# A change to a kernel

A Trainium2 kernel in raw Bass. Each change is traced through the code before it is run; then its result is given, and at the end why.

## The inputs

From the reference program:

~~~python
kernel_name = 'mk_gnn_preln_d2_gnn_r8_99d4df'
~~~

The reference program's inputs, by name, type and shape:

~~~text
x: float32 [6250, 256]
src: int32 [206250]
dst: int32 [206250]
edge_type_8: int32 [206250]
L0_gnn_weight: float32 [8, 256, 256]
L0_gnn_bias: float32 [256]
L1_gnn_W: float32 [256, 256]
L1_gnn_b: float32 [256]
~~~

## The kernel

This version passes the check below. Parts that the changes do not touch are left out, as marked.

~~~python
import concourse.bass as bass
from concourse import mybir
from contextlib import ExitStack
P = 128
LOT = 3
WIN = 16
HALF = 64
LOTS = 11
SUB = 8
SPAN = 4
PAIR = 2
PAD_DST = 30000.0
PAD_NEXT = 31000.0
FAR = 64.0
# ... lines 15 to 21 stand in the diff
HALVES = 2
RING0 = 7
HOTS = 5
AHEAD = 4
LOT_BANKS = 2
LOTS_PER_BANK = 2
NHOT = 8
WRAP = 3
# ... lines 30 to 35 stand in the diff
PACE = 3.85
FIRST_WIN = 13
NOUT = 4
PROJECT_AT = (3, 7)
WIDE = 8
WIDEN_AHEAD = 2
class Dims:
    def __init__(self, n, e, d, rel):
        self.n, self.e, self.d, self.rel = n, e, d, rel
        self.nb = d // P
        self.cps = LOT * LOTS
        self.chunks = -(-e // P)
        self.segs = -(-self.chunks // self.cps)
        self.tiles = -(-(n + HALF) // P)
        self.kt = -(-(self.segs + 1) * LOTS // P)
        self.ncol = self.kt * P * LOT
        self.cols = self.segs * self.cps + LOT
        self.nw = P // SUB
        self.nsub = self.tiles * self.nw
        self.sets = -(-self.nsub // P)
# ... lines 56 to 58 left out
        assert ends[-1] == self.tiles
# ... lines 60 to 64 left out
def program(nc, x, src, dst, etype, w0, b0, w1, b1, out):
    f32, bf16, i32, i16 = mybir.dt.float32, mybir.dt.bfloat16, mybir.dt.int32, mybir.dt.int16
    ALU, ACT, AX = mybir.AluOpType, mybir.ActivationFunctionType, mybir.AxisListType
    D = Dims(x.shape[0], src.shape[0], x.shape[1], w0.shape[0])
    N, E, DF, R, NB, KT, T = D.n, D.e, D.d, D.rel, D.nb, D.kt, D.tiles
# ... lines 70 to 79 left out
    with whole:
        def sb(name, shape, dt, ctx=whole):
            return ctx.enter_context(nc.sbuf_tensor(name, shape, dt))
        def sem(name, ctx=whole):
            return ctx.enter_context(nc.semaphore(name))
        ident = sb("ident", [P, P], f32)
        identb = sb("identb", [P, P], bf16)
        ones = sb("ones", [P, P], bf16)
        iota = sb("iota", [P, R * WIN], bf16)
        iota4 = sb("iota4", [P, P, SPAN], bf16)
        LE = LOT * P
# ... lines 91 to 100 left out
        ps_slot = whole.enter_context(nc.psum_tensor("ps_slot", [P, 6, 512], f32))
        ps_proj = whole.enter_context(nc.psum_tensor("ps_proj", [P, 512], f32))
        ps_aux = whole.enter_context(nc.psum_tensor("ps_aux", [P, 512], f32))
        with ExitStack() as pro:
# ... lines 105 to 121 left out
            KC = KT * LOT
# ... lines 123 to 128 left out
            wst = sb("wst", [P, D.nsub], f32, pro)
# ... lines 130 to 137 left out
            below = sb("below", [P, KC, D.nsub], bf16, pro)
# ... lines 139 to 145 left out
            assert full == KT - 1
# ... lines 147 to 152 left out
            def _(eng):
                eng.wait_ge(S["memx"], 2)
                eng.dma_start(xres[HALF:P, 0, :], x[0:HALF, :]).then_inc(s_x[0], 16)
                for li, (a, b) in enumerate(XL):
# ... lines 157 to 163 left out
                def compare_ends():
# ... lines 165 to 167 left out
                    for i in range(2):
                        eng.dma_start(ends_d[i, 0:D.ncol].rearrange("(k p q) -> p k q", p=P, q=LOT),
                                      ends[:, i, :].rearrange("p (k q) -> p k q", q=LOT)).then_inc(S["endw"], 16)
                    eng.wait_ge(S["endw"], 48)
                    for i, (r, o) in enumerate(((1, 0), (0, 1))):
# ... lines 173 to 179 left out
                for li, (a, b) in enumerate(XL):
# ... lines 181 to 191 left out
            def _(eng):
# ... lines 193 to 211 left out
                def root(li):
                    a, b = XL[li]
                    eng.wait_ge(S["agg"], li + 1)
                    eng.activation(rs[:, a:b], mv[:, a:b, 1], ACT.Sqrt, bias=eps[:, :]).then_inc(S["sd"], 1)
                def first(li):
                    eng.wait_ge(S["nbias"], li + 1)
                    a, b = XL[li]
                    for t in range(a, b):
                        last = eng.activation(xres[:, t, :], xres[:, t, :], ACT.Relu, scale=rs[:, t:t + 1], bias=nb[:, t:t + 1])
                    last.then_inc(S["h32"], 1)
                def copy_weights(r):
                    eng.wait_ge(S["wtp"], r + 1)
                    eng.activation(w0t[:, r, :, :].rearrange("p b o -> p (b o)"), ps_slot[:, (n_edge + r) % 6, 0:NB * DF], ACT.Copy).then_inc(S["wcp"], 1)
                def copy_keys(i):
# ... lines 226 to 228 left out
                    m = min(P, D.cols // LOT - k * P)
                    eng.activation(dest[:, k * LE:k * LE + m * LOT].rearrange("p (l q) -> p q l", q=LOT),
                                   ps_slot[:, i % 6, 0:LE].rearrange("p (q l) -> p q l", q=LOT)[:, :, 0:m], ACT.Copy).then_inc(S["acp"], 1)
# ... lines 232 to 249 left out
            def _(eng):
# ... lines 251 to 256 left out
                eng.iota(chunk_id[:, :], [[P, KT]], base=0, channel_multiplier=1).then_inc(S["const"], 1)
                eng.memset(ident[:, :], 0.0).then_inc(S["cnst0"], 1)
                eng.memset(identb[:, :], 0.0).then_inc(S["cnst0"], 1)
                eng.wait_ge(S["cnst0"], 2)
                for m in (ident, identb):
                    eng.affine_select(out=m[:, :], in_=m[:, :], compare_op=ALU.not_equal, fill=1.0, base=0,
                                      pattern=[[-1, P]], channel_multiplier=1).then_inc(S["const"], 1)
                eng.iota(iota[:, :], [[1, R * WIN]], base=0, channel_multiplier=0,
                         allow_small_or_imprecise_dtypes=True).then_inc(S["const"], 1)
                eng.iota(iota4[:, :, :], [[1, P], [0, SPAN]], base=-HALF, channel_multiplier=0,
# ... lines 267 to 272 left out
                eng.iota(startp[:, :, :], [[SUB * P, D.sets], [1, SUB + 1]], base=-HALF, channel_multiplier=SUB,
                         allow_small_or_imprecise_dtypes=True).then_inc(S["const"], 1)
                eng.memset(padf[:, :], PAD_DST).then_inc(S["padf"], 1)
                eng.iota(wst[:, :], [[SUB, D.nsub]], base=-HALF, channel_multiplier=0,
# ... lines 277 to 287 left out
            def _(eng):
# ... lines 289 to 295 left out
                def edge_ends():
# ... lines 297 to 304 left out
                    chunks = ef[3][:, :, :].rearrange("p k (q j) -> p (k q) j", q=LOT)
# ... lines 306 to 308 left out
                def edge_offsets():
                    step(eng.tensor_reduce(base, ends[:, 0, :].rearrange("p (k q) -> p k q", q=LOT), AX.X, ALU.min))
# ... lines 311 to 313 left out
                def edge_keys():
                    bc = small[:, 1, :].unsqueeze(2).to_broadcast([P, KT, LE])
# ... lines 316 to 319 left out
                def stats(li):
# ... lines 321 to 323 left out
                    for t in range(a, b):
                        last = eng.bn_stats(st6[:, t, :], xres[:, t, :])
                    last.then_inc(S["stat"], 1)
                    eng.wait_ge(S["stat"], li + 1)
                    for t in range(a, b):
                        last = eng.bn_aggr(mv[:, t, :], st6[:, t, :])
                    last.then_inc(S["agg"], 1)
# ... lines 331 to 340 left out
                def copy_starts():
                    eng.wait_ge(S["etp"], n_edge)
                    eng.tensor_copy(relT[:, :], ps_slot[0:KT, (n_edge - 1) % 6, 0:P]).then_inc(S["ecp"], 1)
# ... lines 344 to 408 left out
                for b in range(D.sets):
                    m = min(P, D.nsub - b * P)
                    eng.tensor_scalar(firstx[0:m, b:b + 1], ps_proj[0:m, b:b + 1], float(P), None, ALU.mult).then_inc(S["subc"], 1)
            @block.tensor
            def _(eng):
# ... lines 414 to 416 left out
                for a in (0, 1):
                    for k in range(KT):
                        if ahead(n - 5):
                            eng.wait_ge(S["acp"], n - 5)
                        for q in range(LOT):
                            last = eng.transpose(ps_slot[:, n % 6, q * P:(q + 1) * P], ef[a][:, k, q * P:(q + 1) * P], ident[:, :])
                        last.then_inc(S["etp"], 1)
# ... lines 424 to 426 left out
                eng.transpose(ps_slot[0:KT, n % 6, 0:P], small[:, 2, :], ident[:, :]).then_inc(S["etp"], 1)
# ... lines 428 to 430 left out
                for b in range(D.sets):
                    m = min(P, D.nsub - b * P)
                    for i in range(KC):
                        last = eng.matmul(ps_proj[0:m, b:b + 1], below[:, i, b * P:b * P + m], one_w[:, :], start=(i == 0), stop=(i == KC - 1))
                last.then_inc(S["subp"], 1)
                eng.wait_ge(S["ld_w"], 16)
                for r in range(R):
# ... lines 438 to 443 left out
                    for ib in range(NB):
                        for ob in range(NB):
                            last = eng.transpose(ps_slot[:, (n + r) % 6, ib * DF + ob * P:ib * DF + (ob + 1) * P],
                                                 wld[:, r, ob, ib * P:(ib + 1) * P], ident[:, :])
                    last.then_inc(S["wtp"], 1)
# ... lines 449 to 451 left out
        def shared(layer):
            return dict(table=(table0, table1_any)[layer], table1=table1_any, out=out, idxT=idxT, ident=ident,
                        w0t=w0t, w1=w1, b1=b1, bias0=bias0, dinv=dinv, ps_slot=ps_slot, ps_proj=ps_proj,
                        ps_aux=ps_aux, x=x, src=src, dst=dst, etype=etype, x1_d=x1_d)
        inside = nc.values_load(n_inside[0:1, 0:1], min_val=0, max_val=E)
        with nc.If(inside == E):
            both_layers(nc, D, dict(table0=table0, table1=table1, x=x, x1_d=x1_d, out=out, idxT=idxT, key=keyT,
                                    records=records, firstx=firstx, startp=startp, offr=offr, iota=iota, iota4=iota4, ident=ident,
                                    identb=identb, ones=ones, w0t=w0t, w1=w1, b1=b1, bias0=bias0,
                                    dinv=dinv, ps_slot=ps_slot, ps_proj=ps_proj, ps_aux=ps_aux))
# ... lines 462 to 464 left out
def finishing(nc, D, layer, V, ctx, path):
# ... lines 466 to 468 left out
    R = D.rel if first else 1
    NB, DF, DF3, T = D.nb, D.d, 3 * D.d, D.tiles
    xres, ps_proj, dinv = V.get("xres"), V["ps_proj"], V["dinv"]
    def sb(name, shape, dt):
        return ctx.enter_context(nc.sbuf_tensor(f"{name}_{path}{layer}", shape, dt))
    def sem(name):
        return ctx.enter_context(nc.semaphore(f"{path}{layer}_{name}"))
# ... lines 476 to 494 left out
    def tile_io(eng, t, n=None):
# ... lines 496 to 518 left out
    def finish_act(eng, t):
# ... lines 520 to 524 left out
        eng.activation(h32[:, :], x1[:, :], ACT.Relu, scale=ab[:, 0:1], bias=ab[:, 1:2]).then_inc(E["h32"], 1)
# ... lines 526 to 531 left out
    def finish_dve(eng, t, n=None):
# ... lines 533 to 559 left out
        else:
            scale(eng, t, n)
            leaky(eng, n)
            residual(eng, n)
    def scale(eng, t, n):
# ... lines 565 to 576 left out
    def project(eng, t, part, act_share=True):
# ... lines 578 to 583 left out
        if first:
            if part == 0:
                eng.matmul(ps_proj[:, 0:DF], V["onef"][:, :], V["bias0"][:, :], start=True, stop=False)
            for r in range(part * R // 2, (part + 1) * R // 2):
                for b in range(NB):
                    last = eng.matmul(ps_proj[:, 0:DF], tile_in[:, b, r, :], V["w0t"][:, r, b, :], start=False,
                                      stop=(r == R - 1 and b == NB - 1))
        else:
            last = eng.matmul(ps_proj[:, 0:DF], tile_in[:, part, 0, :], V["w1s"][:, part, :],
                              start=(part == 0), stop=(part == 1))
        if part == 1:
            last.then_inc(s_proj, 1)
    return dict(tile_in=tile_in, hs=hs, E=E, s_proj=s_proj, s_x1=s_x1, s_cpv=s_cpv, s_cpa=s_cpa, s_mark=s_mark,
                tile_io=tile_io, finish_act=finish_act, finish_dve=finish_dve, scale=scale, leaky=leaky, residual=residual, project=project)
class Plan:
# ... lines 599 to 623 stand in the diff
        stored = [end * LOTS + 18 for _, end in D.batch]
        stored[-1] = self.nlot + SEAM
        self.units, self.stash, self.pieces = [], [], {}
        todo = {(g, b) for g in range(D.groups) for b in range(D.batches)}
        started = set()
        self.moved = None
        pe, n, half = 0.0, 0, 0
        while todo or half or n < self.tail:
            pe = max(pe, n * PACE)
            if n < self.nlot:
                pe += 1.3 + 0.28 * len(self.win.get(n - LEAD, ())) + (3.45 if n >= LOTS and n % LOTS in PROJECT_AT else 0.0)
            elif n == self.nlot:
                pe += 14.0
            limit = (n + 1) * PACE + (3.0 if n < self.nlot else 0.0)
            while (half or todo) and pe + 1.2 <= limit and len(self.pieces.get(n, ())) < (2 if n < self.tail else 4):
                if n < self.counts_end and (n in self.pieces or n - 1 in self.pieces):
                    break
                if not half:
# ... lines 642 to 647 left out
                    if not self.stash or self.stash[-1][0] != u[1]:
                        self.stash.append((u[1], n, len(self.units)))
                    self.units.append((u[0], u[1], u[0] not in started, len(self.stash) - 1))
                    started.add(u[0])
                self.pieces.setdefault(n, []).append((len(self.units) - 1, half))
                half = 1 - half
                pe += 0.1 + 0.45 * BATCHES[self.units[-1][1]]
                if not half and self.moved is None and len(self.units) == EARLY_GROUPS * FIRST_BATCHES:
# ... lines 656 to 659 left out
        for m in sorted(self.pieces):
            for u, half in self.pieces[m]:
                self.first_slot.setdefault(u, m)
                self.last_slot[u] = m
        self.group_done = {g: max(i for i, u in enumerate(self.units) if u[0] == g) for g in range(D.groups)}
        ready = sorted((max(self.last_slot[self.group_done[g]] + 1, self.tail + 2), t)
                       for g, (a, end) in enumerate(D.group) for t in range(a, end))
        order = [u for n in sorted(self.pieces) for u in self.pieces[n]]
        early = sum(len(self.pieces[n]) for n in self.pieces if n < self.counts_end)
        self.bank = [0 if i < early else (i - early) % 4 for i in range(len(order))]
        self.before = [max([j for j in range(i) if self.bank[j] == self.bank[i]], default=None) for i in range(len(order))]
        self.fin, slot, here = {}, self.tail, 0
        self.order = [t for _, t in ready]
        for k, (r, t) in enumerate(ready):
# ... lines 674 to 677 left out
            self.fin.setdefault(slot, []).append(k)
            here += 1
        self.slots = max(max(self.fin), self.work) + 3
        self.place_widening(D)
        self.place_counts()
    def place_widening(self, D):
        self.wide = [(u, t) for u, x in enumerate(self.units) for t in range(BATCHES[x[1]])]
        self.wide_first, self.used_first = [], []
        for u, x in enumerate(self.units):
            m = BATCHES[x[1]]
            self.wide_first.append(self.wide_first[-1] + BATCHES[self.units[u - 1][1]] if u else 0)
            self.used_first.append(self.used_first[-1] + BATCHES[self.units[u - 1][1]] - 1 if u else 0)
        self.widen = {}
        slot = 0
        for i, (u, t) in enumerate(self.wide):
            free = self.last_slot[self.wide[i - WIDE][0]] if i >= WIDE else 0
            slot = max(slot, free, self.first_slot[u] - WIDEN_AHEAD)
            self.widen.setdefault(slot, []).append(i)
    def place_counts(self):
        self.count_buf, self.count_before, self.count_turn = [], [], []
        last = {}
        turns = [0] * 4
        for u in range(len(self.units)):
            n = self.first_slot[u]
            allowed = 1 if n < self.counts_end + 4 else 2 if n < self.nlot + 4 else 4
            buf = min(range(allowed), key=lambda i: last.get(i, -1))
            self.count_buf.append(buf)
            self.count_before.append(last.get(buf))
            turns[buf] += 1
            self.count_turn.append(turns[buf])
            last[buf] = u
    def choose(self, D, n, todo, counted, stored):
        def fits(g, b):
            if self.moved is None:
                return g < EARLY_GROUPS and b < FIRST_BATCHES
# ... lines 713 to 719 left out
        return min(ready, key=lambda u: (u[1] != now, u[1], u[0]))
def both_layers(nc, D, V):
# ... lines 722 to 727 left out
    W = R * WIN
    LIM = 2 * P - WIN
    MW = T * PAIR
# ... lines 731 to 734 left out
    PL = Plan(D)
    idxT, iota, iota4, ident, identb, dinv, ps_slot, ps_proj, ps_aux = (
        V[k] for k in ("idxT", "iota", "iota4", "ident", "identb", "dinv", "ps_slot", "ps_proj", "ps_aux"))
# ... lines 738 to 741 left out
    dense_bank = (ps_aux[:, :], ps_slot[:, COUNT_BANK + 3, :], ps_slot[:, COUNT_BANK + 2, :], ps_slot[:, COUNT_BANK + 1, :])
    close_bank = (ps_slot[:, 0, 0:DF], ps_slot[:, 1, 0:DF], ps_slot[:, 2, 0:DF], ps_proj[:, 0:DF])
    NCLOSE = len(close_bank)
    with ExitStack() as ctx:
        def sb(name, shape, dt):
            return ctx.enter_context(nc.sbuf_tensor(f"{name}_f", shape, dt))
        def sem(name):
            return ctx.enter_context(nc.semaphore(f"f_{name}"))
        acc = sb("acc", [P, NQ, (WRAP + 1) * P], f32)
        rows = sb("rows", [P, RING0 * LOT * DF], f32)
        rows0 = rows[:, :].rearrange("p (k c d) -> p k c d", c=LOT, d=DF)
        onehot = sb("onehot", [P, HOTS, LOT, W], f32)
        gap = sb("gap", [P, 2, LOT, W], bf16)
# ... lines 755 to 761 left out
        iota_m = sb("iota_m", [P, MW], bf16)
# ... lines 763 to 773 left out
        key_e = keys[:, 3 * SPAN * P:7 * SPAN * P].rearrange("p (a w s q) -> p a w s q", a=2, s=SPAN, q=2)
        lo_e = keys[:, 7 * SPAN * P:9 * SPAN * P].rearrange("p (a w s) -> p a w s", a=2, s=SPAN)
        bias3 = sb("bias3", [3, DF], bf16)
        hots = sb("hots", [P, NHOT * SPAN * (MW + P)], bf16)
        hot_m = hots[:, 0:NHOT * SPAN * MW].rearrange("p (a s m) -> p a s m", s=SPAN, m=MW)
        hot_lo = hots[:, NHOT * SPAN * MW:].rearrange("p (a l s) -> p a l s", l=P, s=SPAN)
# ... lines 780 to 785 left out
        sums_e = sb("sums_e", [P, NB, EARLY_GROUPS * GC], f32)
        acc_flat = acc[:, :, :].rearrange("p q w -> p (q w)")
        HC = (EARLY_GROUPS - STAGED_GROUPS) * GC + T * P - 2 * EARLY_GROUPS * GC
        sums_l = staging[:, :, :, :].rearrange("p a t w -> p (a t w)").bitcast(f32)[:, 0:NB * STAGED_GROUPS * GC].rearrange("p (b c) -> p b c", b=NB)
        sums_h = hots[:, 0:2 * NB * HC].bitcast(f32).rearrange("p (b c) -> p b c", b=NB)
        xin, zz, yy, hh = (acc_flat[:, a * DF:b * DF].rearrange("p (a d) -> p a d", d=DF)
                           for a, b in ((0, NOUT), (NOUT, 2 * NOUT), (2 * NOUT, 2 * NOUT + 4), (2 * NOUT + 4, 2 * NOUT + 8)))
        OWN = 2 * NOUT + 8
        w1s = acc_flat[:, OWN * DF:(OWN + 2) * DF].rearrange("p (b d) -> p b d", d=DF)
        bias1 = acc_flat[:, (OWN + 2) * DF:(OWN + 3) * DF]
        spare = acc_flat[:, (OWN + 3) * DF:(OWN + 3) * DF + UNIT].bitcast(bf16)
        abufs = (abuf[:, :], keys[:, 0:UNIT], spare[:, 0:UNIT], spare[:, UNIT:2 * UNIT])
        xlast = keys[:, UNIT:UNIT + 2 * DF].bitcast(f32)
# ... lines 799 to 804 stand in the diff
        bias_r = [hs[0:1, 1, 0:DF], hs[0:1, 1, DF:2 * DF]]
        s_iota = sem("iota")
        s_nt = sem("numbers_turned")
        s_nr = sem("number_rows")
        s_np = sem("numbers_in_psum")
        s_bp = sem("bias_pieces")
        s_b3 = sem("bias_moved")
# ... lines 812 to 817 stand in the diff
        s_pe = sem("lot_summed")
        s_acc = sem("lot_added")
        s_ring = sem("acc_ring")
        s_proj = sem("projected")
        s_look = [sem(f"looked{i}") for i in range(2)]
        s_less = sem("less")
        s_off = sem("offsets")
        s_rec = sem("records")
        s_hi = sem("key_parts")
        s_kw = sem("keys")
        s_tp = sem("keys_turned")
        s_ke = sem("keys_copied")
        s_hot = sem("hot")
        s_cnt = sem("counted")
# ... lines 832 to 857 left out
            if s == 0:
                return 0
            return ring_ops(s) + (1 if s % WRAP == 0 else 0)
        def block_of(t):
            return (t % WRAP) * P
        FILLS = -(-LOTS // LOTS_PER_BANK)
        def fill_of(n):
            s, j = divmod(n, LOTS)
            return s * FILLS + j // LOTS_PER_BANK
        def lots_until(f):
            s, i = divmod(f, FILLS)
            return s * LOTS + min((i + 1) * LOTS_PER_BANK, LOTS)
        def lot_part(n):
            a = (n % LOTS) % LOTS_PER_BANK * NQ * WIN
            return ps_slot[:, fill_of(n) % LOT_BANKS, a:a + NQ * WIN]
        def look_of(t):
            return t * D.nw // P
        def parts_of(t):
            return 1 if t in (0, T - 1) else 2
        def counts_stored(g):
            end = D.group[g][1]
            parts = 16 * sum(parts_of(t) for t in range(end))
            return [(s_cw[i], parts) for i in range(2)] + [(s_co[i], 16 * end) for i in range(2)]
        def tiles_stored(t):
            return ((t + 2) // 2, (t + 1) // 2)
        def x_home(t):
            return xlast if t == T - 1 else xt[:, t % 2, :]
        def counts_of(u):
            g, b = PL.units[u][0:2]
            h = (D.group[g][1] - D.group[g][0]) * HALVES
# ... lines 888 to 892 left out
        def count_bank(w):
            return ps_slot[:, COUNT_BANK + w % NCOUNT, :]
# ... lines 895 to 913 left out
        def chain_slots(t):
            base = (t + 1) * LOTS + 9 if t < T - 2 else PL.nlot + 1 + 2 * (t - (T - 2))
# ... lines 916 to 922 left out
        def _(eng):
            eng.iota(iota_m[:, :], [[int(FAR), PAIR], [1, T]], base=0, channel_multiplier=0,
                     allow_small_or_imprecise_dtypes=True).then_inc(s_iota, 1)
            def look(b):
# ... lines 927 to 930 left out
            def fetch(b):
# ... lines 932 to 935 left out
            for n in range(PL.nlot):
                if n in PL.look:
                    look(PL.look[n])
                if n in PL.fetch:
                    fetch(PL.fetch[n])
                k = n % RING0
                if n >= RING0:
                    eng.wait_ge(s_pe, n - RING0 + 1)
                for c in range(LOT):
                    eng.indirect_dma_start(rows0[:, k, c, :], None, V["table0"],
                                           bass.IndirectOffsetOnAxis(ap=idxT[:, n * LOT + c:n * LOT + c + 1], axis=0)).then_inc(s_rows[k], 16)
# ... lines 947 to 953 left out
        def _(eng):
# ... lines 955 to 979 left out
            def load_counts(u):
# ... lines 981 to 984 left out
                elif PL.count_buf[u] == 1:
                    eng.wait_ge(s_cnt, D.nsub)
# ... lines 987 to 996 left out
            def move_back():
# ... lines 998 to 1001 left out
                eng.wait_ge(s_cnt, D.nsub)
                eng.dma_start(sums_h[:, :, 0:(EARLY_GROUPS - STAGED_GROUPS) * GC], sums_d[:, :, STAGED_GROUPS * GC:EARLY_GROUPS * GC]).then_inc(s_back, 16)
            def load_second():
# ... lines 1005 to 1007 left out
                eng.dma_start(bias1, V["b1"].rearrange("(o d) -> o d", o=1).to_broadcast([P, DF])).then_inc(s_w1, 16)
# ... lines 1009 to 1018 left out
            def windows_of(b):
                return min(P, D.nsub - b * P), b * (P // D.nw)
# ... lines 1021 to 1042 left out
            for n in range(PL.slots + 4):
                if n < PL.nlot and n % LOTS == (5 if n >= 2 * LOTS else 0):
                    load_x(n // LOTS)
                if n == PL.nlot - 1:
                    load_x(T - 1)
                if n in PL.degree_out:
                    degrees_out(PL.degree_out[n])
                if n in PL.degree_in:
                    degrees_in(PL.degree_in[n])
# ... lines 1052 to 1063 left out
                if n == PL.counts_end:
# ... lines 1065 to 1067 left out
                for k in PL.fin.get(n + 1, ()):
# ... lines 1069 to 1076 left out
        def _(eng):
            def wrap(s):
                eng.wait_ge(s_acc, s * LOTS)
                eng.activation(acc[:, :, 0:P], acc[:, :, WRAP * P:(WRAP + 1) * P], ACT.Copy).then_inc(s_ring, 1)
            def clear(a, done):
                eng.activation(acc[:, :, a:a + P], ident[:, :].unsqueeze(1).to_broadcast([P, NQ, P]), ACT.Copy, scale=0.0).then_inc(done, 1)
            def clear_tile(t):
                eng.wait_ge(s_proj, t + 1)
                clear(block_of(t), s_ring)
            def evacuate(w):
                h = w // HSUB
                if w % HSUB == 0 and h >= 2:
                    eng.wait_ge(s_cw[h % 2], 16 * sum(parts_of(t) for t in range(h // HALVES)))
                    eng.wait_ge(s_own, h - 1)
                eng.wait_ge(s_cnt, w + 1)
                eng.activation(staging[:, h % 2, :, (w % HSUB) * SUB:(w % HSUB + 1) * SUB],
# ... lines 1093 to 1099 stand in the diff
                               keys.unsqueeze(3).to_broadcast([P, SPAN, P, 2]), ACT.Copy).then_inc(s_ke, 1)
                eng.activation(lo_e[:, b % 2, :, :].rearrange("p w s -> p s w"), lows, ACT.Copy).then_inc(s_ke, 1)
            def own_columns(h):
                t = h // HALVES
                return t * HW, (t + 1) * HW
            def store_others(h):
                a, b = own_columns(h)
                flat = staging[:, h % 2, :, :].rearrange("p t w -> p (t w)")
                eng.wait_ge(s_ev, (h + 1) * HSUB)
                if a > 0:
                    eng.dma_start(counts_d[h, :, 0:a], flat[:, 0:a]).then_inc(s_cw[h % 2], 16)
                if b < T * HW:
                    eng.dma_start(counts_d[h, :, b:T * HW], flat[:, b:T * HW]).then_inc(s_cw[h % 2], 16)
# ... lines 1113 to 1119 left out
            def stage_b(t):
                eng.wait_ge(E["ab"], t + 1)
                if t >= 2:
                    eng.wait_ge(s_st[t % 2], 32 * (t // 2))
                eng.activation(hs[:, t % 2, DF:DF2], x_home(t), ACT.Relu, scale=ab[:, 0:1], bias=ab[:, 1:2]).then_inc(E["h32"], 1)
                eng.wait_ge(E["h32"], t + 1)
                eng.activation(hs[:, t % 2, 0:DF].bitcast(f32r), hs[:, t % 2, DF:DF2], ACT.Copy).then_inc(E["hi"], 1)
            def widen(i):
                u, t = PL.wide[i]
                if i >= WIDE:
                    v, q = PL.wide[i - WIDE]
                    if q == BATCHES[PL.units[v][1]] - 1:
                        eng.wait_ge(s_dn, piece_no(v, 1) + 1)
                    else:
                        eng.wait_ge(s_used, PL.used_first[v] + q + 1)
                eng.wait_ge(s_ab[PL.count_buf[u]], 16 * PL.count_turn[u])
# ... lines 1136 to 1166 stand in the diff
                for w in PL.win.get(n - LEAD - 2, ()):
                    if w % HSUB == HSUB - 1:
                        store_own(w // HSUB)
                for w in PL.win.get(n - LEAD, ()):
                    evacuate(w)
                s, j = divmod(n, LOTS)
                if n < PL.nlot and s > 0:
                    if j == 0 and s % WRAP == 0:
                        wrap(s)
                    if j == 2 and s % WRAP == 0:
                        eng.wait_ge(s_ring, ring_before(s))
                        clear(WRAP * P, s_ring)
                    if j == 10 and (s - 1) % WRAP:
                        clear_tile(s - 1)
# ... lines 1181 to 1184 left out
                for w in PL.win.get(n - LEAD, ()):
                    if w % HSUB == HSUB - 1:
                        store_others(w // HSUB)
                for i in PL.widen.get(n, ()):
                    widen(i)
        @block.vector
        def _(eng):
# ... lines 1192 to 1196 left out
            def accumulate(n, off):
                s, j = divmod(n, LOTS)
                eng.wait_ge(s_pe, lots_until(fill_of(n)))
# ... lines 1200 to 1208 left out
                win = acc[:, :, a:a + 2 * P][:, :, bass.ds(off[j], WIN)]
                part = lot_part(n).rearrange("p (q w) -> p q w", w=WIN)
                eng.tensor_tensor(win, part, win, ALU.add).then_inc(s_acc, 1)
# ... lines 1212 to 1254 left out
                    if b >= 2:
                        eng.wait_ge(s_do[b - 2], 16)
                    eng.tensor_tensor(degrees[:, b % 2, :], n_less[:, 1:SUB + 1], n_less[:, 0:SUB], ALU.subtract).then_inc(s_deg, 1)
            def window_keys(b, step):
                if step == 0:
                    eng.wait_ge(s_rec, 16 * SPAN * (b + 1))
                    if b > 0:
                        eng.wait_ge(s_tp, b)
                    eng.tensor_scalar(hi_i[:, :, :], rec2[:, :, :, 1], HALF - (P - 1) / 2.0, 1.0 / P, ALU.add, ALU.mult).then_inc(s_hi, 1)
                    for i in range(SPAN):
                        last = eng.tensor_scalar(key_w[:, i, :], rec2[:, i, :, 0], V["startp"][:, b, PAIR * i:PAIR * i + 1], FAR, ALU.subtract, ALU.mult)
                    last.then_inc(s_hi, 1)
                else:
# ... lines 1268 to 1285 stand in the diff
                    eng.wait_ge(s_co[h % 2], 16 * (h // 2))
                t, d = h // HALVES, (h % HALVES) * HW
                eng.tensor_tensor(own[:, h % 2, :], staging[:, h % 2, t, :], identb[:, d:d + HW], ALU.add).then_inc(s_own, 1)
            def add_dense(u, half):
                i = piece_no(u, half)
                first = PL.units[u][2]
                g = PL.units[u][0]
                home, a, n = group_columns(g, u >= PL.moved)
                eng.wait_ge(s_dn, i + 1)
                if first and EARLY_GROUPS <= g < 2 * EARLY_GROUPS:
                    eng.wait_ge(s_away, 16)
                if first and g >= 2 * EARLY_GROUPS:
                    eng.wait_ge(s_cnt, D.nsub)
# ... lines 1299 to 1316 left out
                eng.wait_ge(s_y, k + 1)
                if k >= 4:
                    eng.wait_ge(s_z, k - 3)
                eng.scalar_tensor_tensor(hh[:, k % 4, :], yy[:, k % 4, :], 0.2, yy[:, k % 4, :], ALU.mult, ALU.max).then_inc(s_lk, 1)
            eng.memset(xt[:, :, :], 0.0).then_inc(E["x0"], 1)
            eng.tensor_copy(bias_w[:, 0, :], V["bias0"][:, :]).then_inc(s_bp, 1)
            eng.wait_ge(s_bp, 1)
            eng.tensor_tensor(bias_r[0], V["bias0"][:, :], bias_w[:, 0, :], ALU.subtract).then_inc(s_bp, 1)
            eng.wait_ge(s_bp, 2)
            eng.tensor_copy(bias_w[:, 1, :], bias_r[0]).then_inc(s_bp, 1)
            eng.wait_ge(s_bp, 3)
            eng.tensor_tensor(bias_r[1], bias_r[0], bias_w[:, 1, :], ALU.subtract).then_inc(s_bp, 1)
# ... lines 1329 to 1334 stand in the diff
                ended = n - 1
                if 0 <= ended < PL.nlot and ended + 1 == lots_until(fill_of(ended)):
                    for lot in range(lots_added, ended + 1):
                        s, j = divmod(lot, LOTS)
                        if j == 0:
# ... lines 1340 to 1345 stand in the diff
                    stage_a(STAGE_A[n])
                if n in STAGE_B:
                    stage_b(STAGE_B[n])
                if n in STAGE_C:
                    stage_c(STAGE_C[n])
                if n == PL.counts_end + 1:
                    eng.wait_ge(s_cnt, D.nsub)
                    eng.memset(xlast, 0.0).then_inc(E["x0"], 1)
                for w in PL.win.get(n - LEAD - 1, ()):
                    if w % HSUB == HSUB - 1:
                        add_own(w // HSUB)
                if n in PL.count_at:
# ... lines 1358 to 1365 stand in the diff
        def _(eng):
            def sum_lot(n):
# ... lines 1368 to 1374 stand in the diff
                for b in range(NB):
                    for c in range(LOT):
                        last = eng.matmul(o[:, b * W:(b + 1) * W], rows0[:, k, c, b * P:(b + 1) * P], onehot[:, n % HOTS, c, :],
                                          start=(c == 0), stop=(c == LOT - 1))
                last.then_inc(s_pe, 1)
            def project(t, part):
                a = block_of(t)
                if part == 0:
                    eng.wait_ge(s_acc, min(t + 1, SEGS) * LOTS)
                    if t > 0:
                        eng.wait_ge(E["x1"], t)
                    eng.wait_ge(s_b3, 16)
                    eng.matmul(ps_proj[:, 0:DF], V["ones"][0:3, :], bias3[:, :], start=True, stop=False)
                for r in range(part * R // 2, (part + 1) * R // 2):
                    for b in range(NB):
                        last = eng.matmul(ps_proj[:, 0:DF], acc[:, b * R + r, a:a + P], V["w0t"][:, r, b, :], start=False,
                                          stop=(r == R - 1 and b == NB - 1))
# ... lines 1392 to 1398 stand in the diff
                    eng.wait_ge(s_ke, 2 * (turn_of[w] + 1))
                o = count_bank(w)
                for j in range(SPAN):
                    last = eng.matmul(o[:, j * MW:(j + 1) * MW], hot_lo[:, w % NHOT, :, j], hot_m[:, w % NHOT, j, :], start=True, stop=True)
                last.then_inc(s_cnt, 1)
            def turn_keys(b):
                eng.wait_ge(s_kw, 2 * (b + 1))
                if PL.turn_win[b] >= NCOUNT:
                    eng.wait_ge(s_ev, PL.turn_win[b] - NCOUNT + 1)
                for k, of in enumerate((key_w, lo_w)):
                    for i in range(SPAN):
                        last = eng.transpose(turned(b)[:, (k * SPAN + i) * P:(k * SPAN + i + 1) * P], of[:, i, :], identb[:, :])
                last.then_inc(s_tp, 1)
            def dense(u, half):
# ... lines 1413 to 1420 left out
                elif PL.bank[i]:
                    eng.wait_ge(s_ev, D.nsub)
                for t in range(m):
# ... lines 1424 to 1426 left out
                    for p in range(2):
                        last = eng.matmul(o, stash[:, k % 2, t, p * DF + half * P:p * DF + (half + 1) * P].bitcast(f32r), wide_of(w, u),
                                          start=(t == 0 and p == 0), stop=(t == m - 1 and p == 1))
                    if half == 1 and t < m - 1:
                        last.then_inc(s_used, 1)
                last.then_inc(s_dn, 1)
            def project1(k):
# ... lines 1434 to 1436 left out
                if k >= NCLOSE:
                    eng.wait_ge(s_y, k - NCLOSE + 1)
                else:
                    eng.wait_ge(s_acc, PL.nlot)
                    eng.wait_ge(E["x1"], T)
                    eng.wait_ge(s_w1, 32)
                o = close_bank[k % NCLOSE]
                for b in range(NB):
                    last = eng.matmul(o, home[:, b, a:a + P], w1s[:, b, :], start=(b == 0), stop=(b == NB - 1))
                last.then_inc(s_pj, 1)
            def turn_numbers():
                for i in range(SPAN):
# ... lines 1449 to 1454 stand in the diff
                eng.transpose(m_numbers, number_rows[0:MW, SPAN * P:(SPAN + 1) * P], identb[0:MW, 0:MW]).then_inc(s_np, 1)
            turn_numbers()
            for n in range(PL.slots):
                if n < PL.nlot:
                    sum_lot(n)
                if n < PL.nlot and n >= LOTS and n % LOTS in PROJECT_AT:
                    project(n // LOTS - 1, PROJECT_AT.index(n % LOTS))
                for t in (T - 2, T - 1):
                    if n == PL.nlot + 2 * (t - (T - 2)):
                        project(t, 0)
                        project(t, 1)
                for w in PL.win.get(n - LEAD, ()):
                    count(w)
                if n in PL.turn_at:
                    turn_keys(PL.turn_at[n])
                for u, half in PL.pieces.get(n, ()):
                    dense(u, half)
                for k in PL.fin.get(n, ()):
                    project1(k)
def aggregate_any(nc, D, layer, V):
# ... lines 1475 to 1477 left out
    R = D.rel if first else 1
# ... lines 1479 to 1481 left out
    idxT, ps_slot, ps_aux, dinv, ident = (V[k] for k in ("idxT", "ps_slot", "ps_aux", "dinv", "ident"))
# ... lines 1483 to 1486 left out
    with ExitStack() as ctx:
        def sb(name, shape, dt):
            return ctx.enter_context(nc.sbuf_tensor(f"{name}_a{layer}", shape, dt))
        def sem(name):
            return ctx.enter_context(nc.semaphore(f"a{layer}_{name}"))
# ... lines 1492 to 1525 left out
        with nc.Block() as block:
# ... lines 1527 to 1555 left out
            def _(eng):
# ... lines 1557 to 1562 left out
                else:
                    eng.dma_start(w1s[:, :, :], V["w1"].rearrange("(b p) o -> p b o", p=P)).then_inc(s_w1, 16)
                    eng.dma_start(bias1[:, :], V["b1"].rearrange("(o d) -> o d", o=1).to_broadcast([P, DF])).then_inc(s_w1, 16)
                    eng.wait_ge(s_w1, 32)
                eng.wait_ge(s_ch, SETUP)
                for i, (a, b) in enumerate(((V["dst"], dst_p), (V["etype"], typ_p))):
# ... lines 1569 to 1575 left out
                def body(c):
# ... lines 1577 to 1581 left out
                    for a, row, col in ((dst_p, drow, dcol), (typ_p, trow, tcol)):
                        part = a[bass.ds(c * P, P)]
                        eng.dma_start(row[:, :], part.rearrange("(o p) -> o p", o=1).to_broadcast([P, P])).then_inc(s_ld, 16)
# ... lines 1585 to 1588 left out
            def _(eng):
# ... lines 1590 to 1602 left out
                assert n[0] == SETUP
                eng.wait_ge(s_c, 2)
                def body(c):
# ... lines 1606 to 1619 left out
                    step(eng.tensor_scalar(same[:, :], krow[:, :], kcol[:, :], None, ALU.is_equal), at)
# ... lines 1621 to 1631 left out
                    assert n[0] == STEPS
# ... lines 1633 to 1643 left out
        with nc.Block() as block:
# ... lines 1645 to 1659 left out
            def _(eng):
                def body(t):
                    if ahead(CH + 1 + t):
                        eng.wait_ge(s_new, CH + 1 + t)
                    for i in range(R * NB):
                        r, b = divmod(i, NB)
                        last = eng.transpose(ps_slot[:, i // 4, (i % 4) * P:(i % 4 + 1) * P], big[:, r, b * P:(b + 1) * P], ident[:, :])
                    last.then_inc(s_tp, 1)
# ... lines 1668 to 1674 left out
            def _(eng):
                eng.sem_inc(s_free, 1)
                def body(t):
# ... lines 1678 to 1691 left out
                    for q in range(-(-R // per)):
                        m = min(per, R - q * per)
                        last = eng.tensor_copy(tin[:, q * per:q * per + m, :, :],
                                               ps_slot[:, q, 0:m * NB * P].rearrange("p (r b w) -> p r b w", r=m, b=NB))
                    last.then_inc(F["s_cpv"], 1)
# ... lines 1697 to 1700 left out
def kernel(**inputs):
# ... lines 1702 to 1707 left out
    for name in _INS:
        a = _np.ascontiguousarray(inputs[name])
        arrays[f"in_{name}_dram"] = a
        args.append(nc.dram_tensor(f"in_{name}_dram", a.shape, _mybir.dt.from_np(a.dtype), kind="ExternalInput").ap())
    shape = tuple(inputs['x'].shape)
    args.append(nc.dram_tensor("out_0_dram", shape, _mybir.dt.float32, kind="ExternalOutput").ap())
# ... lines 1714 to 1716 left out
~~~

## The check

Each version is built for the chip and then run in the instruction-level simulator with its race detector on. The run must end, and the outputs must be finite and agree with the reference within bounds. A version can fail by a data race, a semaphore race, a deadlock, NaN or inf, wrong values, a read of memory that it has not written, or a refusal by the build. The simulator fills memory that was never written with NaN and refuses most reads of bytes that still belong to an earlier tile.

## Change 1, to the kernel above

~~~diff
--- before.py
+++ after.py
@@ -15,7 +15,7 @@
 GROUP = 4
 EARLY_GROUPS = 6
 STAGED_GROUPS = 3
-FIRST_BATCHES = 4
+FIRST_BATCHES = 3
 MOVE_SLOTS = 5
 BATCH = 5
 BATCHES = (5, 5, 5, 5, 5, 5, 5, 5, 3, 2, 2, 3)
@@ -30,6 +30,7 @@
 COUNT_BANK = 2
 NCOUNT = 3
 IOTA_BANK = 5
+DVE_AHEAD = 3
 LEAD = 3
 PARTS = ((0, 8), (1, 7), (2, 6), (3, 4, 5))
 SEAM = 8
@@ -599,25 +600,26 @@
     def __init__(self, D):
         self.nlot = D.segs * LOTS
         self.tail = self.nlot + SEAM
-        last_window = D.nsub * 3 // 8
+        last_window = D.nsub * 5 // 16
         self.counts_end = FIRST_WIN + last_window + LEAD + 4
         self.win = {}
-        for w in range(D.nsub):
-            self.win.setdefault(FIRST_WIN + w * last_window // D.nsub, []).append(w)
+        assert D.nsub % 2 == 0 and NHOT % 2 == 0
+        for w in range(0, D.nsub, 2):
+            self.win.setdefault(FIRST_WIN + w * last_window // D.nsub, []).extend((w, w + 1))
         counted = [FIRST_WIN + (end * D.nw - 1) * last_window // D.nsub + LEAD + 9 for _, end in D.group]
         self.look, self.fetch, self.count_at, self.key_at, self.turn_at = {}, {}, {}, {}, {}
         self.degree_out, self.degree_in = {}, {}
         for b in range(D.sets):
             due = FIRST_WIN + b * P * last_window // D.nsub
-            self.look[due - 44 if b else 0] = b
+            self.look[due - 36 if b else 0] = b
             for i in range(len(PARTS)):
-                self.count_at[(due - 42 if b else 0) + i] = (b, i)
-            self.degree_out[due - 38 if b else 4] = b
-            self.degree_in[due - 36 if b else 6] = b
-            self.fetch[due - 30 if b else 5] = b
+                self.count_at[(due - 34 if b else 0) + i] = (b, i)
+            self.degree_out[due - 30 if b else 4] = b
+            self.degree_in[due - 28 if b else 6] = b
+            self.fetch[due - 22 if b else 5] = b
             for i in range(2):
-                self.key_at[(due - 18 if b else 8) + i] = (b, i)
-            self.turn_at[due - 14 if b else 10] = b
+                self.key_at[(due - 13 if b else 8) + i] = (b, i)
+            self.turn_at[due - 9 if b else 10] = b
         self.turn_win = {}
         for n, b in self.turn_at.items():
             self.turn_win[b] = min(w for m, ws in self.win.items() if m + LEAD > n for w in ws)
@@ -799,6 +801,7 @@
         numbers = ps_slot[:, IOTA_BANK, :].bitcast(bf16)
         lo_numbers = numbers[:, 0:SPAN * P].rearrange("p (l s) -> p l s", s=SPAN)
         m_numbers = numbers[:, SPAN * P:SPAN * P + MW]
+        lot_numbers = ps_slot[:, IOTA_BANK, (SPAN * P + MW) // 2:(SPAN * P + MW) // 2 + W]
         turned_numbers = ps_slot[:, COUNT_BANK, :].bitcast(bf16)
         number_rows = hots[:, 0:(SPAN + 1) * P]
         bias_w = hs[0:1, 0, 0:3 * DF // 2].bitcast(bf16).rearrange("o (p d) -> o p d", d=DF)
@@ -812,6 +815,7 @@
         s_rows = [sem(f"rows{k}") for k in range(RING0)]
         s_gap = sem("gap")
         s_oh = sem("onehot")
+        s_oh2 = sem("onehot_odd")
         s_deg = sem("degrees")
         s_do = [sem(f"degrees_out{b}") for b in range(D.sets)]
         s_di = [sem(f"degrees_in{b}") for b in range(D.sets)]
@@ -1093,7 +1097,7 @@
                                count_bank(w)[:, 0:SPAN * MW].rearrange("p (d t) -> p t d", t=T), ACT.Copy).then_inc(s_ev, 1)
             def copy_keys(b):
                 if b >= 2:
-                    eng.wait_ge(s_hot, P * (b - 1))
+                    eng.wait_ge(s_hot, P // 2 * (b - 1))
                 eng.wait_ge(s_tp, b + 1)
                 keys, lows = (turned(b)[:, i * SPAN * P:(i + 1) * SPAN * P].rearrange("p (s w) -> p s w", s=SPAN) for i in range(2))
                 eng.activation(key_e[:, b % 2, :, :, :].rearrange("p w s q -> p s w q"),
@@ -1136,31 +1140,32 @@
                 counts = counts_of(u)[:, :, t * HW:(t + 1) * HW]
                 eng.activation(wide_of(i, u).rearrange("p (h c) -> p h c", c=HW), counts, ACT.Copy).then_inc(s_wide, 1)
             def build_gap(n):
-                if n >= 2:
-                    eng.wait_ge(s_oh, n - 1)
+                if n >= 4:
+                    eng.wait_ge(s_oh, n // 2 - 1)
                 for c in range(LOT):
-                    last = eng.activation(gap[:, n % 2, c, :], iota[:, :], ACT.Abs, scale=-1.0, bias=V["key"][:, n * LOT + c:n * LOT + c + 1])
+                    last = eng.activation(gap[:, n // 2 % 2, c, :], iota[:, :], ACT.Abs, scale=-1.0, bias=V["key"][:, n * LOT + c:n * LOT + c + 1])
                 last.then_inc(s_gap, 1)
             def build_onehot(n):
-                eng.wait_ge(s_gap, n + 1)
+                eng.wait_ge(s_gap, n // 2 + 1)
                 if n >= HOTS:
                     eng.wait_ge(s_pe, n - HOTS + 1)
-                eng.activation(onehot[:, n % HOTS, :, :], gap[:, n % 2, :, :], ACT.Relu, scale=-1.0, bias=1.0).then_inc(s_oh, 1)
+                eng.activation(onehot[:, n % HOTS, :, :], gap[:, n // 2 % 2, :, :], ACT.Relu, scale=-1.0, bias=1.0).then_inc(s_oh, 1)
             def copy_numbers():
                 eng.wait_ge(s_nt, 1)
                 eng.activation(number_rows[:, 0:SPAN * P], turned_numbers[:, 0:SPAN * P], ACT.Copy).then_inc(s_nr, 1)
                 eng.activation(number_rows[0:MW, SPAN * P:(SPAN + 1) * P], turned_numbers[0:MW, SPAN * P:(SPAN + 1) * P], ACT.Copy).then_inc(s_nr, 1)
             build_gap(0)
             for n in range(AHEAD):
-                build_gap(n + 1)
-                build_onehot(n)
+                if n % 2 == 0:
+                    build_gap(n + 2)
+                    build_onehot(n)
                 if n == 0:
                     copy_numbers()
                 clear(n * P, s_zero)
-            for n in range(PL.slots):
-                if n + AHEAD < PL.nlot:
-                    if n + AHEAD + 1 < PL.nlot:
-                        build_gap(n + AHEAD + 1)
+            for n in range(0, PL.slots):
+                if n % 2 == 0 and n + AHEAD < PL.nlot:
+                    if n + AHEAD + 2 < PL.nlot:
+                        build_gap(n + AHEAD + 2)
                     build_onehot(n + AHEAD)
                 if n - 1 in PL.turn_at:
                     copy_keys(PL.turn_at[n - 1])
@@ -1268,18 +1273,22 @@
                     eng.wait_ge(s_hi, 2 * b + 2)
                     eng.scalar_tensor_tensor(lo_w[:, :, :], hi_i[:, :, :], -float(P), rec2[:, :, :, 1], ALU.mult, ALU.add).then_inc(s_kw, 1)
                     eng.tensor_tensor(key_w[:, :, :], key_w[:, :, :], hi_i[:, :, :], ALU.add).then_inc(s_kw, 1)
-            def build_hot(w):
+            def build_hots(w):
                 b, k = divmod(w, P)
+                a = w % NHOT
                 eng.wait_ge(s_ke, 2 * (b + 1))
                 if w >= NHOT:
-                    eng.wait_ge(s_cnt, w - NHOT + 1)
-                if w == 0:
-                    eng.wait_ge(s_np, 1)
-                eng.tensor_tensor(hot_m[:, w % NHOT, :, :].rearrange("p s (m q) -> p s m q", q=2),
-                                  m_numbers.rearrange("p (m q) -> p m q", q=2).unsqueeze(1).to_broadcast([P, SPAN, MW // 2, 2]),
-                                  key_e[:, b % 2, k, :, :].unsqueeze(2).to_broadcast([P, SPAN, MW // 2, 2]), ALU.is_equal)
-                eng.tensor_tensor(hot_lo[:, w % NHOT, :, :], lo_numbers,
-                                  lo_e[:, b % 2, k, :].unsqueeze(1).to_broadcast([P, P, SPAN]), ALU.is_equal).then_inc(s_hot, 1)
+                    eng.wait_ge(s_cnt, w - NHOT + 2)
+                eng.tensor_tensor(hot_m[:, a:a + 2, :, :].rearrange("p a s (m q) -> p (a s) m q", q=2),
+                                  m_numbers.rearrange("p (m q) -> p m q", q=2).unsqueeze(1).to_broadcast([P, 2 * SPAN, MW // 2, 2]),
+                                  key_e[:, b % 2, k:k + 2, :, :].rearrange("p w s q -> p (w s) q").unsqueeze(2).to_broadcast([P, 2 * SPAN, MW // 2, 2]), ALU.is_equal)
+                eng.tensor_tensor(hot_lo[:, a:a + 2, :, :], lo_numbers.unsqueeze(1).to_broadcast([P, 2, P, SPAN]),
+                                  lo_e[:, b % 2, k:k + 2, :].unsqueeze(2).to_broadcast([P, 2, P, SPAN]), ALU.is_equal).then_inc(s_hot, 1)
+            def build_onehot(n):
+                if n >= HOTS:
+                    eng.wait_ge(s_pe, n - HOTS + 1)
+                eng.tensor_tensor(onehot[:, n % HOTS, :, :], lot_numbers.unsqueeze(1).to_broadcast([P, LOT, W]),
+                                  V["key"][:, n * LOT:(n + 1) * LOT].unsqueeze(2).to_broadcast([P, LOT, W]), ALU.is_equal).then_inc(s_oh2, 1)
             def add_own(h):
                 eng.wait_ge(s_ev, (h + 1) * HSUB)
                 if h >= 2:
@@ -1329,6 +1338,9 @@
             eng.wait_ge(s_bp, 4)
             eng.tensor_copy(bias_w[:, 2, :], bias_r[1]).then_inc(s_bp, 1)
             eng.wait_ge(s_iota, 1)
+            eng.wait_ge(s_np, 1)
+            for n in range(1, DVE_AHEAD, 2):
+                build_onehot(n)
             off = None
             lots_added = 0
             for n in range(PL.slots):
@@ -1340,6 +1352,8 @@
                             off = starts(s)
                         accumulate(lot, off)
                     lots_added = ended + 1
+                if (n + DVE_AHEAD) % 2 and n + DVE_AHEAD < PL.nlot:
+                    build_onehot(n + DVE_AHEAD)
                 for u, half in PL.pieces.get(n - 1, ()):
                     add_dense(u, half)
                 if n in STAGE_A:
@@ -1358,8 +1372,8 @@
                     offsets(*PL.count_at[n])
                 if n in PL.key_at:
                     window_keys(*PL.key_at[n])
-                for w in PL.win.get(n, ()):
-                    build_hot(w)
+                for w in PL.win.get(n, ())[::2]:
+                    build_hots(w)
                 for k in PL.fin.get(n - 1, ()):
                     close(k)
         @block.tensor
@@ -1368,7 +1382,7 @@
                 o = lot_part(n)
                 k = n % RING0
                 eng.wait_ge(s_rows[k], 16 * LOT * (n // RING0 + 1))
-                eng.wait_ge(s_oh, n + 1)
+                eng.wait_ge(s_oh2 if n % 2 else s_oh, n // 2 + 1)
                 f = fill_of(n)
                 if f >= LOT_BANKS:
                     eng.wait_ge(s_acc, lots_until(f - LOT_BANKS))
@@ -1392,7 +1406,7 @@
                 if part == 1:
                     last.then_inc(s_proj, 1)
             def count(w):
-                eng.wait_ge(s_hot, w + 1)
+                eng.wait_ge(s_hot, w // 2 + 1)
                 if w >= NCOUNT:
                     eng.wait_ge(s_ev, w - NCOUNT + 1)
                 if w in turn_of:
@@ -1449,6 +1463,7 @@
                     eng.transpose(turned_numbers[:, i * P:(i + 1) * P], iota4[:, i * (P // SPAN):(i + 1) * (P // SPAN), :].rearrange("p l s -> p (l s)"), identb[:, :])
                 eng.wait_ge(s_iota, 1)
                 eng.transpose(turned_numbers[0:MW, SPAN * P:(SPAN + 1) * P], iota_m[:, :], identb[:, :]).then_inc(s_nt, 1)
+                eng.matmul(lot_numbers, identb[:, :], iota[:, :], start=True, stop=True)
                 eng.wait_ge(s_nr, 2)
                 for i in range(SPAN):
                     eng.transpose(numbers[:, i * P:(i + 1) * P], number_rows[:, i * P:(i + 1) * P], identb[:, :])
~~~

### Trace

1. The diff in order.
 - FIRST_BATCHES goes from 4 to 3, and DVE_AHEAD = 3 is new.
 - In Plan, `last_window` is `D.nsub * 5 // 16`, windows are placed in pairs, and the look/count/degree/fetch/key/turn offsets shrink.
 - `lot_numbers` is a new fp32 view in bank IOTA_BANK = 5.
 - `s_oh2` is a new semaphore.
 - `copy_keys` waits for `P // 2 * (b - 1)`.
 - On ScalarE, `build_gap` and `build_onehot` run for even lots only.
 - On VectorE, `build_hots` makes two windows, and a new `build_onehot` makes odd lots from `lot_numbers` and the key.
 - VectorE's wait on `s_np` moves ahead of its main loop.
 - On TensorE, `sum_lot` picks `s_oh2` or `s_oh`, `count` waits `w // 2 + 1`, and one matmul fills `lot_numbers`.

2. Ring of gaps. Does an even lot overwrite a gap in use? The issue order is gap 0, gap 2, onehot 0, gap 4, onehot 2, gap 6, onehot 4. Gap 4 takes slot 0 and waits `s_oh` >= 1, so onehot 0 is done. Gap 6 takes slot 1 and waits 2, so onehot 2 is done. Onehot 4 waits `s_gap` >= 3, which gaps 0, 2, 4 give. In the last trip, lot m has its gap built two slots earlier under `n + AHEAD + 2 < PL.nlot`. Closed.

3. Ring of onehots, HOTS = 5. Lot 5 (VectorE) reuses slot 0 of lot 0 (ScalarE) and waits `s_pe` >= 1. Lot 6 (ScalarE) reuses slot 1 of lot 1 (VectorE) and waits 2. PE waited for each onehot before its matmul, so both overwrites are ordered. PE waits `s_oh2` >= 1 for lot 1 and 2 for lot 3. VectorE builds lot 1 before the loop and lot 3 in slot 0. Each semaphore has one incrementing engine. Closed.

4. Paired windows. For w = 8, slots 0 and 1 are reused and the wait is `s_cnt` >= 2, so windows 0 and 1 are counted. Window 9 waits `s_hot` >= 5, which is the fifth pair. For b = 2, `copy_keys` waits 64 pairs, that is windows 0 to 127, the last users of half 0. k is even, so k + 1 stays in set b. The `(a s)` and `(w s)` merges have matching strides (MW; 2), giving [P, 8, MW/2, 2]. `hot_lo` gives [P, 2, 128, 4] on both inputs. One input is in PSUM and one in SBUF, which VectorE may do. Closed.

5. Does the denser schedule deadlock? nsub = 16T, so `last_window` = 5T and an even w sits at 13 + floor(5w/16). `build_hots(w)` in VectorE slot n needs window w - 7, of pair w - 8, placed at least floor(2.5) = 2 slots earlier. PE counts it by slot n + 1. There `sum_lot(n + 1)` needs a onehot from VectorE slot n - 2 and accumulation up to lot n - 1 at most, done early in VectorE slot n, before the hots. ScalarE's evacuation precedes its `wrap` in a slot. No cycle is found.

6. Set 1: due = 13 + 40 = 53, so look 17, offsets 19 to 22, degrees 23 and 25, fetch 31, keys 40 and 41, turn 44, copy 45. `turn_win` is 94, whose bank was last used by window 91, evacuated in slot 44. No inversion. The lines that place the `moved` slot (656 to 659) are left out, so FIRST_BATCHES cannot be fully checked.

7. Who writes `lot_numbers`? `eng.matmul(lot_numbers, identb[:, :], iota[:, :], start=True, stop=True)` writes fp32 words 256 + T to 256 + T + W. With R = 8 (the name's r8), W = 128. `m_numbers` ends at word 256 + T, so there is no overlap. A count output of 4 * 2T words must fit 512, so T <= 64 and the end is at most 448. The later 2-byte transposes clear accumulation bits, not data. VectorE waits `s_np`, raised by a later TensorE instruction, and TensorE completes matmuls in order. The first read is covered.

8. How long must these words live? The old readers of bank 5 were `build_hot` alone, ending once all windows are built. The new reader is `if (n + DVE_AHEAD) % 2 and n + DVE_AHEAD < PL.nlot: build_onehot(n + DVE_AHEAD)`, running to the last odd lot. Who else writes bank 5? `dense_bank = (ps_aux[:, :], ps_slot[:, COUNT_BANK + 3, :], ...)`, and COUNT_BANK + 3 = 5. It is entry 1, and the diff leaves it unchanged.

9. When is entry 1 used? `self.bank = [0 if i < early else (i - early) % 4 ...]`, with `early` counting pieces before `counts_end`. The second piece after `counts_end` therefore gets bank 5. `counts_end` = 13 + 5T + 3 + 4 = 5T + 20. For nlot: the projections in the loop reach tile segs - 2, and tiles T - 2 and T - 1 come after it, so segs is T - 1 and nlot = 11T - 11. The count end is earlier whenever T is 6 or more; six early groups of four tiles put T above that. With T = 40 as an example, 220 against 429. `place_counts` also treats `counts_end + 4` and `nlot + 4` as successive phases.

10. Are pieces placed in that span? After the windows, a slot costs PE 1.3 against PACE 3.85, plus 3.45 in two slots of eleven, and a five-tile piece costs 2.35. The budget admits pieces in most slots. Only 18 units are confined to the early set, and every group has 12 batches, so work remains.

11. Does anything hold that write back? The printed gate is `elif PL.bank[i]: eng.wait_ge(s_ev, D.nsub)`, which covers count evacuation only. PE in slot m has waited for onehots up to lot m. VectorE may meanwhile be reading `lot_numbers` for lots m + 1 to m + 3. The wait in `build_onehot` is `s_pe` >= n - HOTS + 1, which says nothing of the dense piece. A full group gives 4 * 2 * 64 = 512 columns, the whole bank, so words from 256 + T are overwritten. The write and reads are unordered. The Trainium skill's PSUM page also counts a TensorE write against a VectorE access of one bank and quadrant as a collision. Reads after that write would take dense sums for column numbers, giving wrong onehots.

12. Weighing. The rings, pair counts and shapes hold. The fault is bank 5 used for both `lot_numbers` and dense pieces between `counts_end` and `nlot`. The unordered write against VectorE's reads should be reported while running, before the outputs can be compared; wrong values are the second face of it. The left-out lines of `dense` could add a wait, but no printed line makes VectorE's reading of `lot_numbers` end before it. A data race is forecast.

Verdict before the run: it fails with a data race (chance of passing: 6 in 100).

### Result

The version failed with a data race.

~~~text
PsumBankConflict: PSUM bank conflict (core 0): DVE READ(ps_slot) and the earlier PE WRITE(ps_slot) both use PSUM bank 5, partitions 0-31, and nothing orders them: the earlier instruction is PE instruction #6086 and engine DVE is only synchronized with PE instructions through #6066.
Prior Instruction I-34171 :  PE Matmult out=[dt.float32@ps_slot_set+2560:[[3072, 128], [1, 512]]] in=[dt.float32r@wide_f_set+2048:[[4096, 128], [1, 512]], dt.float32r@stash_f_set+3328:[[5120, 128], [1, 128]]] start_tensor_calc=False stop_tensor_calc=False tile_size=(128, 128) tile_position=(0, 0) 
Current Instruction I-20771 : DVE TensorTensor wait:S[f_lot_summed]>=269 out=[dt.float32@onehot_f_set+1152:[[1920, 128], [1, 384]]] in=[dt.float32@ps_slot_set+2866:[[3072, 128], [0, 3], [1, 128]], dt.float32@keyT_set+819:[[1620, 128], [1, 3], [0, 128]]] op=AluOpType.is_equal  update:S[f_onehot_odd]++1
~~~

## Trying a fix

Steps 8 to 11 found it. Offset 2866 - 2560 = 306 = 256 + T gives T = 50; key column 819 is lot 273. PE's 512-column dense write meets that DVE read in bank 5. Dense entry 1 needs bank 2, and `close_bank` must give it up for bank 5.

~~~diff
--- before.py
+++ after.py
@@ -742,6 +742,6 @@
     degrees_d = nc.dram_tensor("degrees_d", (D.sets * P, SUB), f32).ap()
     counts_d = nc.dram_tensor("counts_d", (T * HALVES, P, T * HW), bf16).ap()
-    dense_bank = (ps_aux[:, :], ps_slot[:, COUNT_BANK + 3, :], ps_slot[:, COUNT_BANK + 2, :], ps_slot[:, COUNT_BANK + 1, :])
-    close_bank = (ps_slot[:, 0, 0:DF], ps_slot[:, 1, 0:DF], ps_slot[:, 2, 0:DF], ps_proj[:, 0:DF])
+    dense_bank = (ps_aux[:, :], ps_slot[:, COUNT_BANK, :], ps_slot[:, COUNT_BANK + 2, :], ps_slot[:, COUNT_BANK + 1, :])
+    close_bank = (ps_slot[:, 0, 0:DF], ps_slot[:, 1, 0:DF], ps_slot[:, IOTA_BANK, 0:DF], ps_proj[:, 0:DF])
     NCLOSE = len(close_bank)
     with ExitStack() as ctx:
~~~

Bank 2 is free once `s_ev` reaches `D.nsub`, which the first piece in entry 1 already awaits. `project1` first writes bank 5 after `s_acc` >= nlot, when PE has consumed every odd onehot, so no read of `lot_numbers` remains. Dense and closing banks stay disjoint and no wait is added. The risks are an omitted line that names a bank directly, and a second fault in the moved schedule that the race hid; neither looks likely. Chance of passing: 82 in 100.

The patched version passed the check.

The run confirms that the two bank swaps remove the conflict in the simulator; the patched version was not run on a chip. The patch cures the fault: dense pieces leave bank 5, and closing writes enter it only after `lot_numbers` is dead. It adds no wait and gives up no part of the change. That the first piece in entry 1 "already awaits" `s_ev` likely holds, since the branch before that `elif` is left out. Neither changed line was tested alone.

## Why change 1 failed

The deciding rule is in the message and in the Trainium skill's PSUM page: TensorE and VectorE on one bank and quadrant need ordering. On a chip the two accesses could collide, and the dense sums would replace the column numbers that later odd lots still need, so a wait that only kept one read and one write apart would not be enough. Before the change `build_hot` was the only reader of the numbers in that bank, and `eng.wait_ge(s_ev, D.nsub)` implied that every window had been built and counted, so those reads were over.

The trace in hindsight. Steps 8 to 11 decided it: bank 5's extended reads, `dense_bank` entry 1, the span from `counts_end` to `nlot`, and the gate on `s_ev` alone.

Step 11 is false in "for lots m + 1 to m + 3". While a piece of slot m runs, VectorE can reach slot m + 1, where `build_onehot` for lot m + 4 precedes `add_dense` and its `s_dn` wait. The range ends at m + 4. Step 8's "The old readers of bank 5 were `build_hot` alone" holds for the numbers only: the dense sums of entry 1 also lay in bank 5, and `add_dense` takes them up after its `s_dn` wait.

The result settles the doubt about a hidden wait in `dense`, and T (50, so 270 against `nlot` 539). Step 6's left-out `moved` lines stay unread, though the patched version passed with `FIRST_BATCHES` = 3. Step 12 also rested partly on left-out lines of `dense`. Values after the overwrite: not run.

To carry over. When a change makes a constant in a PSUM bank be read for longer, list every later user of that bank, including rotating bank tables the change leaves alone, and find the wait that ends the new reads before their first write.
